# Final combine stage: expert-row pairs summed by an accumulating DMA in place of vector adds

A Trainium2 kernel in raw Bass, reviewed for correctness before it was run.

## The reference

~~~python
import numpy as np
import jax
import jax.numpy as jnp
def _softmax(x, axis=-1):
    return jax.nn.softmax(x, axis=axis)
def _gelu(x):
    return jax.nn.gelu(x, approximate=True)
def _silu(x):
    return jax.nn.silu(x)
def _sigmoid(x):
    return jax.nn.sigmoid(x)
def _layernorm(x, axis=-1, eps=1e-05):
    m = jnp.mean(x, axis=axis, keepdims=True)
    v = jnp.var(x, axis=axis, keepdims=True)
    return (x - m) / jnp.sqrt(v + eps)
def _scatter_add(tgt, idx, src, axis=0):
    return tgt.at[idx].add(src)
def _segment_sum(src, seg, n):
    return jax.ops.segment_sum(src, seg, n)
kernel_name = 'mk_sandwich_d1_jaxref_r4_e68805'
def setup_inputs(seed: int=0):
    np.random.seed(seed)
    _w = jnp.asarray
    def _L0_attn_setup():
        import jax, jax.numpy as jnp
        import numpy as np
        B, S, D = (2, 512, 256)
        H, DQ, DV = (16, 64, 64)
        key = jax.random.key(seed)
        k1, k2, k3, k4, k5 = jax.random.split(key, 5)
        scale = 0.02
        return {'x': jax.random.normal(k1, (B, S, D), dtype=jnp.float32), 'w_q': jax.random.normal(k2, (H, DQ, D), dtype=jnp.float32) * scale, 'w_k': jax.random.normal(k3, (H, DQ, D), dtype=jnp.float32) * scale, 'w_v': jax.random.normal(k4, (H, DV, D), dtype=jnp.float32) * scale, 'w_o': jax.random.normal(k5, (D, H * DV), dtype=jnp.float32) * scale}
    _L0_attn_in = _L0_attn_setup()
    def _L0_ffn_setup():
        import jax, jax.numpy as jnp
        import numpy as np
        HID = 256
        NH = 16
        NKV = 4
        HD = HID // NH
        E = 8
        TOPK = 2
        FFN = 512
        EPS = 1e-05
        THETA = 10000.0
        def _rmsnorm(x, w):
            var = jnp.mean(x * x, axis=-1, keepdims=True)
            return x * jax.lax.rsqrt(var + EPS) * w
        def _rope_tables(S):
            inv_freq = 1.0 / THETA ** (jnp.arange(0, HD, 2, dtype=jnp.float32) / HD)
            freqs = jnp.arange(S, dtype=jnp.float32)[:, None] * inv_freq[None, :]
            emb = jnp.concatenate([freqs, freqs], axis=-1)
            return (jnp.cos(emb), jnp.sin(emb))
        def _apply_rope(t, cos, sin):
            t1, t2 = jnp.split(t, 2, axis=-1)
            rot = jnp.concatenate([-t2, t1], axis=-1)
            return t * cos[None, :, None, :] + rot * sin[None, :, None, :]
        key = jax.random.key(seed)
        ks = jax.random.split(key, 6)
        B, S = (1, 512)
        x = jax.random.normal(ks[0], (B, S, HID), dtype=jnp.float32)
        wqkv = jax.random.normal(ks[1], ((NH + 2 * NKV) * HD, HID), dtype=jnp.float32) * 0.02
        wo = jax.random.normal(ks[2], (HID, NH * HD), dtype=jnp.float32) * 0.02
        gate_w = jax.random.normal(ks[3], (E, HID), dtype=jnp.float32) * 0.02
        w13 = jax.random.normal(ks[4], (E, 2 * FFN, HID), dtype=jnp.float32) * 0.02
        w2 = jax.random.normal(ks[5], (E, HID, FFN), dtype=jnp.float32) * 0.02
        return {'x': x, 'ln1_w': jnp.ones((HID,), jnp.float32), 'ln2_w': jnp.ones((HID,), jnp.float32), 'wqkv': wqkv, 'wo': wo, 'gate_w': gate_w, 'w13': w13, 'w2': w2}
    _L0_ffn_in = _L0_ffn_setup()
    _d = {'L0_attn_x': _L0_attn_in['x'], 'L0_attn_w_q': _L0_attn_in['w_q'], 'L0_attn_w_k': _L0_attn_in['w_k'], 'L0_attn_w_v': _L0_attn_in['w_v'], 'L0_attn_w_o': _L0_attn_in['w_o'], 'L0_ffn_ln1_w': _L0_ffn_in['ln1_w'], 'L0_ffn_ln2_w': _L0_ffn_in['ln2_w'], 'L0_ffn_wqkv': _L0_ffn_in['wqkv'], 'L0_ffn_wo': _L0_ffn_in['wo'], 'L0_ffn_gate_w': _L0_ffn_in['gate_w'], 'L0_ffn_w13': _L0_ffn_in['w13'], 'L0_ffn_w2': _L0_ffn_in['w2']}
    _x0 = _d['L0_attn_x']
    _d['L0_attn_x'] = jax.random.normal(jax.random.fold_in(jax.random.key(seed), 1), (4, 1024, 256), dtype=_x0.dtype)
    del _x0
    return _d
def reference(L0_attn_x, L0_attn_w_q, L0_attn_w_k, L0_attn_w_v, L0_attn_w_o, L0_ffn_ln1_w, L0_ffn_ln2_w, L0_ffn_wqkv, L0_ffn_wo, L0_ffn_gate_w, L0_ffn_w13, L0_ffn_w2):
    def _L0_attn_ref(x, w_q, w_k, w_v, w_o):
        import jax, jax.numpy as jnp
        import numpy as np
        B, S, D = (2, 512, 256)
        H, DQ, DV = (16, 64, 64)
        b, s, d = x.shape
        q = jnp.einsum('bsd,hqd->bhsq', x, w_q)
        k = jnp.einsum('bsd,hqd->bhsq', x, w_k)
        v = jnp.einsum('bsd,hvd->bhsv', x, w_v)
        scores = jnp.einsum('bhsq,bhtq->bhst', q, k)
        causal = jnp.triu(jnp.ones((s, s), dtype=bool), k=1)
        masked = jnp.where(causal, -jnp.inf, scores)
        dq = w_q.shape[1]
        weights = jax.nn.softmax(masked / jnp.sqrt(jnp.float32(dq)), axis=-1)
        out = jnp.einsum('bhst,bhtv->bhsv', weights, v)
        cat = out.transpose(0, 2, 1, 3).reshape(b, s, -1)
        return jnp.einsum('bsf,df->bsd', cat, w_o)
    def _L0_ffn_ref(x, ln1_w, ln2_w, wqkv, wo, gate_w, w13, w2):
        import jax, jax.numpy as jnp
        import numpy as np
        HID = 256
        NH = 16
        NKV = 4
        HD = HID // NH
        E = 8
        TOPK = 2
        FFN = 512
        EPS = 1e-05
        THETA = 10000.0
        def _rmsnorm(x, w):
            var = jnp.mean(x * x, axis=-1, keepdims=True)
            return x * jax.lax.rsqrt(var + EPS) * w
        def _rope_tables(S):
            inv_freq = 1.0 / THETA ** (jnp.arange(0, HD, 2, dtype=jnp.float32) / HD)
            freqs = jnp.arange(S, dtype=jnp.float32)[:, None] * inv_freq[None, :]
            emb = jnp.concatenate([freqs, freqs], axis=-1)
            return (jnp.cos(emb), jnp.sin(emb))
        def _apply_rope(t, cos, sin):
            t1, t2 = jnp.split(t, 2, axis=-1)
            rot = jnp.concatenate([-t2, t1], axis=-1)
            return t * cos[None, :, None, :] + rot * sin[None, :, None, :]
        B, S, _ = x.shape
        h = _rmsnorm(x, ln1_w)
        qkv = jnp.einsum('bsh,oh->bso', h, wqkv)
        q = qkv[..., :NH * HD].reshape(B, S, NH, HD)
        k = qkv[..., NH * HD:(NH + NKV) * HD].reshape(B, S, NKV, HD)
        v = qkv[..., (NH + NKV) * HD:].reshape(B, S, NKV, HD)
        cos, sin = _rope_tables(S)
        q = _apply_rope(q, cos, sin)
        k = _apply_rope(k, cos, sin)
        groups = NH // NKV
        k = jnp.repeat(k, groups, axis=2)
        v = jnp.repeat(v, groups, axis=2)
        scale = HD ** (-0.5)
        scores = jnp.einsum('bqhd,bkhd->bhqk', q, k) * scale
        causal = jnp.tril(jnp.ones((S, S), dtype=bool))
        scores = jnp.where(causal[None, None], scores, jnp.finfo(scores.dtype).min)
        probs = jax.nn.softmax(scores, axis=-1)
        attn = jnp.einsum('bhqk,bkhd->bqhd', probs, v).reshape(B, S, NH * HD)
        x = x + jnp.einsum('bso,ho->bsh', attn, wo)
        h = _rmsnorm(x, ln2_w).reshape(-1, HID)
        T = h.shape[0]
        logits = jnp.einsum('th,eh->te', h, gate_w)
        rprobs = jax.nn.softmax(logits.astype(jnp.float32), axis=-1)
        topw, topi = jax.lax.top_k(rprobs, TOPK)
        topw = topw / jnp.sum(topw, axis=-1, keepdims=True)
        wfull = jnp.zeros((T, E), jnp.float32).at[jnp.arange(T)[:, None], topi].set(topw)
        wfull = wfull.astype(h.dtype)
        out = jnp.zeros((T, HID), h.dtype)
        for e in range(E):
            w1 = w13[e, :FFN]
            w3 = w13[e, FFN:]
            g = jax.nn.silu(h @ w1.T) * (h @ w3.T)
            out = out + jnp.einsum('tf,hf->th', g, w2[e]) * wfull[:, e:e + 1]
        return x + out.reshape(B, S, HID)
    x = L0_attn_x
    x = x + _layernorm(_L0_attn_ref(_layernorm(x, axis=-1), L0_attn_w_q, L0_attn_w_k, L0_attn_w_v, L0_attn_w_o), axis=-1)
    x = x + _layernorm(_L0_ffn_ref(_layernorm(x, axis=-1), L0_ffn_ln1_w, L0_ffn_ln2_w, L0_ffn_wqkv, L0_ffn_wo, L0_ffn_gate_w, L0_ffn_w13, L0_ffn_w2), axis=-1)
    return x
_drawn_inputs = setup_inputs
def setup_inputs(seed=0):
    import zlib
    import numpy as np
    out = dict(_drawn_inputs(seed))
    spreads = {'L0_ffn_ln1_w': (1.0, 0.6), 'L0_ffn_ln2_w': (1.0, 0.6)}
    factors = {'L0_ffn_gate_w': 8.0, 'L0_ffn_w13': 7.027, 'L0_ffn_w2': 7.069}
    for name, (base, spread) in spreads.items():
        noise = np.random.default_rng([zlib.crc32(name.encode()), seed]).standard_normal(out[name].shape)
        drawn = base * np.exp(spread * noise) if base else spread * noise
        out[name] = jnp.asarray(drawn.astype(out[name].dtype))
    for name, factor in factors.items():
        out[name] = (out[name] * factor).astype(out[name].dtype)
    return out
~~~

## The kernel before

This version passed the check below.

Parts that the change does not touch are left out, as marked.

~~~python
from contextlib import ExitStack
import numpy as np
import concourse.bass as bass
from concourse import mybir
F32 = mybir.dt.float32
F32R = mybir.dt.float32r
BF16 = mybir.dt.bfloat16
ALU = mybir.AluOpType
ACT = mybir.ActivationFunctionType
AX = mybir.AxisListType
P = 128
BANK = 512
B, S, D = 4, 1024, 256
TOK = B * S
NT = TOK // P
KD = D // P
ST_N = S // P
EPS = 1e-5
NEG = -1e30
H1, DH1 = 16, 64
PAIRS = H1 // 2
UNITS = [(c, j) for c in range(S // BANK) for j in range((c + 1) * BANK // P)]
NU = len(UNITS)
LAST = [n for n, (c, j) in enumerate(UNITS) if j == (c + 1) * BANK // P - 1]
MAXU = [(i, c) for i in range(ST_N) for c in range(i * P // BANK + 1)]
# ... lines 26 to 29 left out
def normalise(nc, x, hold, sems):
    with ExitStack() as ctx:
        sb = lambda name, shape, dt=F32: ctx.enter_context(nc.sbuf_tensor(name, shape, dt))
        def sem(name):
            sems.append(nc.alloc_semaphore(name=name))
            return sems[-1]
        X = sb("n_x", [P, NT, D])
        XN = sb("n_xn", [P, 4, D])
# ... lines 38 to 45 left out
        T = [ctx.enter_context(nc.psum_tensor(f"n_T{i}", [P, KD, 2, P], F32)) for i in range(2)]
# ... lines 47 to 70 left out
        def _(dve):
            for i in range(4):
                dve.wait_ge(x_in[i], 16)
                for t in range(Q4 * i, Q4 * (i + 1)):
                    dve.bn_stats(stats[:, t, :], X[:, t, :]).then_inc(step, 1)
                base = (Q4 + 8) * i + Q4
                dve.wait_ge(step, base)
# ... lines 78 to 103 left out
        def _(pe):
            pe.wait_ge(id_set, 2)
            pe.sem_inc(turned, 2)
            with pe.Fori(0, NT // 4) as g:
                for k in range(2):
# ... lines 109 to 113 left out
                    last.then_inc(turned, 1)
def moments(dve, link, stats, mean2, diff, var):
    link(dve.tensor_tensor(mean2[:, :], stats[:, :, 1], stats[:, :, 4], ALU.add))
    link(dve.tensor_tensor(diff[:, :], stats[:, :, 1], stats[:, :, 4], ALU.subtract))
# ... lines 118 to 123 left out
MAXN = [(h, i, c) for first, c0 in ((True, 0), (False, 0), (False, 1)) for h in range(2) for i, c in MAXU
        if (i < BANK // P) == first and c == c0]
NMAX = len(MAXN)
MAX_BANKS1 = 3
MAX_COUNT = (3, 3, 2, 3, 3, 2, 2, 2, 2, 2, 0, 0)
MAX_SLOT = [list(range(sum(MAX_COUNT[:n]), sum(MAX_COUNT[:n + 1]))) for n in range(NU)]
# ... lines 130 to 132 left out
GROUPS = NU // 2
PV_SLOT = {2: 0, 4: 1, 6: 2, 8: 3, 10: 4}
RING = 5
ADDS = [n for n, (c, j) in enumerate(UNITS) if j > 0]
ADD_LAG = 2
SUM_SLOT = (7, 2)
TAKE_SLOT = (5, 1)
INVERT_SLOT = (10, 5)
NORM_SLOT = (2, 9)
WO_SLOT, WO_GROUPS = 7, ST_N // 2
FOLD = BANK // P
HALF = BANK // 2
SUM_ROWS = 32
def attention_one(nc, hold, w_pair, w_out, inv_rows):
    rows = hold.rearrange("p b k s -> p b (k s)").rearrange("p b (t d) -> p (b t) d", d=D)
    with ExitStack() as ctx:
        sb = lambda name, shape, dt=F32: ctx.enter_context(nc.sbuf_tensor(name, shape, dt))
        ps = lambda name, shape, dt=F32: ctx.enter_context(nc.psum_tensor(name, shape, dt))
        sem = lambda name: ctx.enter_context(nc.semaphore(name))
        xT = sb("a_xT", [P, KD, S])
        W = [sb(f"a_W{i}", [P, KD, 3, P]) for i in range(2)]
        Wo = sb("a_Wo", [P, PAIRS, D])
        QR = [[sb(f"a_QR{i}{h}", [P, S], F32R) for h in range(2)] for i in range(2)]
        KR = [[sb(f"a_KR{i}{h}", [P, S], F32R) for h in range(2)] for i in range(2)]
        QS = [[sb(f"a_QS{i}{h}", [DH1 + 1, S], F32R) for h in range(2)] for i in range(2)]
        KS = [[sb(f"a_KS{i}{h}", [DH1 + 1, S], F32R) for h in range(2)] for i in range(2)]
        V = [[sb(f"a_V{i}{h}", [P, ST_N, DH1]) for h in range(2)] for i in range(2)]
        cat = sb("a_cat", [P, PAIRS, S])
        U = [sb(f"a_U{c}", [P, BANK]) for c in range(2)]
# ... lines 162 to 173 left out
        SC = [ps(f"a_SC{h}", [P, BANK]) for h in range(2)]
        MX = [ps(f"a_MX{i}", [P, BANK]) for i in range(MAX_BANKS1)]
        O = ps("a_O", [P, BANK])
        PK = ps("a_PK", [P, BANK])
        PV = ps("a_PV", [P, BANK])
# ... lines 179 to 189 left out
        NA = len(ADDS)
# ... lines 191 to 193 left out
        N = B * PAIRS
        def run(eng, step, end=lambda: None):
            step(0, None, None, None, 1)
            step(1, 0, None, None, 0, begins=True)
# ... lines 198 to 204 left out
            end()
        def add(eng, n2, n, h):
            c, j = UNITS[n]
            a = first_col(c, j)
            if is_diag(c, j):
                eng.wait_ge(s["masked"], n2 * (2 * ST_N) + 2 * j + h + 1)
            else:
                eng.wait_ge(s["exp_done"], n2 * N2 + 2 * n + h + 3)
            if j == 1:
                eng.wait_ge(s["pv_done"], n2 * N2 + N2 + 2 * (n - 1) + h + 1)
            else:
                eng.wait_ge(added[h], n2 * NA + NA + ADDS.index(n))
            eng.tensor_tensor(acc[h][c][:, a:], acc[h][c][:, a:], buffer(n, h)[:, a:], ALU.add).then_inc(added[h], 1)
        def late_add(eng, n3, n2, n, h):
            if n3 is not None and n + NU - ADD_LAG < NU:
                add(eng, n3, n + NU - ADD_LAG, h)
# ... lines 221 to 296 left out
        def _(act):
# ... lines 298 to 315 left out
            def step(n0, n1, n2, n3, p, begins=False, wo=None):
                for n, (ch, j) in enumerate(UNITS):
# ... lines 318 to 329 left out
                    for h in range(2):
                        if n2 is not None:
# ... lines 332 to 335 left out
                            else:
# ... lines 337 to 339 left out
                                act.wait_ge(added[h], n2 * NA + NA + m + 1)
                            act.activation(buffer(n, h)[:, a:], SC[h][:, a:], ACT.Exp, scale=DH1 ** -0.5).then_inc(s["exp_done"], 1)
                        if n1 is not None and n == Q1_SLOT:
                            feed_q(n1, p, 1, h)
# ... lines 344 to 593 left out
GROUP = H2 // KV2
QK2 = (H2 + KV2) * DH2
QKV2 = QK2 + KV2 * DH2
Q_PARTS = (0, 0, 0, 1, 1, 2)
K_PARTS = (0, 1, 2, 0, 1, 0)
PARTS = len(Q_PARTS)
STACK = PARTS * DH2
HEADS2 = H2 + KV2
def counted(eng, sem, base):
    n = [0]
    def link(ins):
        n[0] += 1
        ins.then_inc(sem, 1)
        eng.wait_ge(sem, base + n[0])
    return link
def project_two(nc, x, hold, w_qkv, ln1, cos2, sin2, norm_z, shift_z, V2, stack_dram, sems):
    rows = hold.rearrange("p b k s -> p (b k s)").rearrange("p (t d) -> p t d", d=D)
    with ExitStack() as ctx:
        sb = lambda name, shape, dt=F32: ctx.enter_context(nc.sbuf_tensor(name, shape, dt))
        ps = lambda name, shape, dt=F32: ctx.enter_context(nc.psum_tensor(name, shape, dt))
        def sem(name):
            sems.append(nc.alloc_semaphore(name=name))
            return sems[-1]
        X = sb("p_x", [P, NT, D])
        Y = sb("p_y", [P, 4, D])
# ... lines 619 to 625 left out
        HN = [sb(f"p_hn{i}", [P, 2, D]) for i in range(2)]
        hT = [sb(f"p_hT{i}", [P, KD, 2, P]) for i in range(2)]
        T = [ps(f"p_T{i}", [P, KD, 2, P]) for i in range(2)]
# ... lines 629 to 631 left out
        QKV = [ps(f"p_QKV{i}", [P, BANK]) for i in range(4)]
# ... lines 633 to 639 left out
        NR = NT // 2
        def pairs(eng, step):
            step(0, 0)
            with eng.Fori(0, NR // 2 - 1) as u:
# ... lines 644 to 686 left out
        def tile_of(t, n, k):
            return t[:, bass.ds(n, 1), :].rearrange("p a d -> p (a d)")
        @block.vector
        def _(dve):
            sm = {k: v[:, :] for k, v in small.items()}
            for t in range(NT):
                dve.bn_stats(stats[:, t, :], rows[:, t, :]).then_inc(s["step"], 1)
            dve.wait_ge(s["step"], NT)
            link = counted(dve, s["step"], NT)
            moments(dve, link, stats, small["mean2"], small["diff"], small["var"])
            dve.sem_inc(s["var_ready"], 1)
            dve.wait_ge(s["std_ready"], 1)
            link(dve.reciprocal(sm["scale"], sm["std"]))
            link(dve.scalar_tensor_tensor(out=sm["shift"], in0=sm["mean2"], scalar=-0.5, in1=sm["scale"],
                                          op0=ALU.mult, op1=ALU.mult))
            dve.sem_inc(s["var_ready"], 1)
            dve.sem_inc(s["y_used"], 4)
            base = NT + 8
            for i in range(4):
                dve.wait_ge(x_in[i], 16)
                for f in range(2 * i, 2 * i + 2):
# ... lines 708 to 710 left out
                    for t in range(4 * f, 4 * f + 4):
                        dve.wait_ge(s["y_used"], t + 5)
                        dve.bn_stats(stats[:, t, :], rows[:, t, :]).then_inc(s["step"], 1)
            dve.wait_ge(s["step"], base + NT)
            link = counted(dve, s["step"], base + NT)
            moments(dve, link, stats, small["mean2"], small["diff"], small["var"])
            dve.sem_inc(s["var_ready"], 1)
            dve.wait_ge(s["std_ready"], 2)
# ... lines 719 to 736 left out
            def narrow(r, p):
                for u in range(2):
                    t = r * 2 + u
                    dve.tensor_scalar(HN[p][:, u, :], tile_of(rows, t, 0),
                                      small["hscale"][:, bass.ds(t, 1)], small["hshift"][:, bass.ds(t, 1)],
                                      ALU.mult, ALU.add).then_inc(s["hn_ready"], 1)
            def cross(t, i):
# ... lines 744 to 746 left out
                C = cos[:, bass.ds(t % ST_N, 1), :].to_broadcast([P, HEADS2, DH2])
                qk = QKV[i][:, 0:QK2].rearrange("p (h d) -> p h d", d=DH2)
                X4 = crs[i][:, :].rearrange("p (h d) -> p h d", d=DH2)
                half = DH2 // 2
                dve.tensor_tensor(rot[i][:, :].rearrange("p (h d) -> p h d", d=DH2), qk, C, ALU.mult).then_inc(s["crossed"], 1)
                for a in range(2):
                    dve.tensor_tensor(X4[:, :, a * half:(a + 1) * half], qk[:, :, (1 - a) * half:(2 - a) * half],
                                      sin[:, bass.ds(t % ST_N, 1), a * half:(a + 1) * half].to_broadcast([P, HEADS2, half]),
                                      ALU.mult).then_inc(s["crossed"], 1)
            def rest(t, i):
# ... lines 757 to 775 left out
        def _(act):
            act.wait_ge(s["var_ready"], 1)
            act.activation(small["std"][:, :], small["var"][:, :], ACT.Sqrt).then_inc(s["std_ready"], 1)
            act.wait_ge(s["var_ready"], 2)
            for t in range(NT):
                act.wait_ge(s["y_used"], t + 1)
                act.activation(Y[:, t % 4, :], rows[:, t, :], ACT.Identity, scale=small["scale"][:, t:t + 1],
                               bias=small["shift"][:, t:t + 1]).then_inc(s["y_ready"], 1)
            for n in range(2):
                act.wait_ge(s["var_ready"], 3 + n)
                act.activation(small["std"][:, :], small["var"][:, :], ACT.Sqrt).then_inc(s["std_ready"], 1)
            act.wait_ge(s["w_in"], 64)
            act.wait_ge(s["ones_set"], 1)
            act.sem_inc(s["v_copied"], 4)
            def feed(r, p):
                act.wait_ge(s["turned"], r + 1)
                for kt in range(KD):
                    act.activation(hT[p][:, kt, :, :], T[p][:, kt, :, :], ACT.Copy, scale=ln[:, kt:kt + 1]).then_inc(s["hT_ready"], 1)
            def values(t, i):
                act.wait_ge(s["qkv_ready"], t + 1)
# ... lines 796 to 859 left out
TRAIL = 2
STACK_SLOTS = (0, 3, 8, 12, 16)
MAX_START = 6
TAKE2 = (24, 8)
HALF_MAX = (16, NU2)
TURN_SLOTS = (MAX_START + 20, MAX_START + 3)
SCORE_BANKS, MAX_BANKS = 3, 3
OUT_SLOTS = (16 + LAG2 + 5, LAG2 + 3)
MAX_AT = {k: [n for n in range(NU2) if n + MAX_START == k] for k in range(MAX_START + NU2)}
SHARED = [x for k in range(NU2) for x in [("stack", n) for n, at in enumerate(STACK_SLOTS) if at == k]
          + [("max", u) for u in MAX_AT.get(k, ())] + [("late", u) for u in MAX_AT.get(k + NU2, ())]]
def share_banks():
    free, last, bank = [0] * MAX_BANKS, [-1] * MAX_BANKS, {}
    for m, x in enumerate(SHARED):
        b = min(range(MAX_BANKS), key=lambda i: (max(free[i], m), last[i]))
        bank[x], last[b] = b, m
        free[b] = m + (STACK_HOLD if x[0] == "stack" else MAX_HOLD)
    return bank
STACK_HOLD, MAX_HOLD = 5, 2
SHARED_BANK = share_banks()
SHARED_USES = [sum(SHARED_BANK[x] == b for x in SHARED) for b in range(MAX_BANKS)]
LATE_USES = [sum(SHARED_BANK[x] == b and x[0] == "late" for x in SHARED) for b in range(MAX_BANKS)]
def used_so_far(n1, n2, x):
    bank = SHARED_BANK[x]
    mine = [y[0] for y in SHARED[:SHARED.index(x)] if SHARED_BANK[y] == bank]
    if n2 is None:
        return LATE_USES[bank] + len(mine) - mine.count("late")
    if n1 is None:
        return (n2 + 1) * SHARED_USES[bank] + mine.count("late")
    return n1 * SHARED_USES[bank] + len(mine)
def attention_two(nc, stack_dram, V2, A2):
    with ExitStack() as ctx:
        sb = lambda name, shape, dt=F32: ctx.enter_context(nc.sbuf_tensor(name, shape, dt))
        ps = lambda name, shape, dt=F32: ctx.enter_context(nc.psum_tensor(name, shape, dt))
        sem = lambda name: ctx.enter_context(nc.semaphore(name))
        stk = [sb(f"b_stk{i}", [P, ST_N, GROUP + 1, STACK], BF16) for i in range(2)]
        V = [sb(f"b_V{i}", [P, ST_N, 2 * DH2]) for i in range(2)]
        Q = [sb(f"b_Q{i}", [STACK + 2, 2, GROUP, BANK], BF16) for i in range(2)]
        K = [sb(f"b_K{i}", [STACK + 2, S], BF16) for i in range(2)]
        probs = [sb(f"b_P{i}", [P, BANK]) for i in range(RING2)]
        OT = [sb(f"b_OT{i}", [P, BANK]) for i in range(2)]
# ... lines 901 to 908 left out
        SC = [ps(f"b_SC{i}", [P, BANK]) for i in range(SCORE_BANKS)]
        MX = [ps(f"b_MX{i}", [P, BANK]) for i in range(MAX_BANKS)]
        O = ps("b_O", [P, BANK])
        SM = ps("b_SM", [P, BANK])
        TR = [m[0:STACK, :].bitcast(BF16) for m in MX]
# ... lines 914 to 920 left out
        block = ctx.enter_context(nc.Block())
        def run(eng, step):
            step(0, None, None, 0)
            step(1, 0, None, 1)
# ... lines 925 to 929 left out
        def _(pool):
# ... lines 931 to 938 left out
            def step(n1, n2, n3, p):
                if n2 is None:
                    return
                for k, (c, j, h) in enumerate(UNITS2):
                    if is_diag(c, j):
# ... lines 944 to 978 left out
        def _(act):
# ... lines 980 to 985 left out
            def step(n1, n2, n3, p):
                for k, (c, j, h) in enumerate(UNITS2):
                    if n2 is not None:
# ... lines 989 to 991 left out
                        act.activation(probs[k % RING2][:, a:], SC[k % SCORE_BANKS][:, a:], ACT.Exp,
                                       scale=DH2 ** -0.5).then_inc(s["exp_done"], 1)
                        if k == TAKE2[0]:
                            turn_out(n2, 0)
# ... lines 996 to 1008 left out
        def _(dve):
# ... lines 1010 to 1047 left out
            def turn(n, c):
                dve.wait_ge(s["turn_ready"], n * 2 + c + 1)
                dve.wait_ge(minus_in[c], n * 32 + 1)
                T = SM[0:GROUP * ST_N // 2, 0:P]
# ... lines 1052 to 1176 left out
EXPERTS, FFN = 8, 512
KF = FFN // P
SLOTS = (2 * TOK + EXPERTS * (P - 1)) // P
SLOTS += SLOTS % 2
HOT = 8
BATCHES = 2 * NT // HOT
U32 = mybir.dt.uint32
DUMP = 2 * TOK
EARLY_REST, EARLY_ROUNDED = 3, 7
def round_w13(act, W13, W13R, e):
    return act.activation(W13R[:, e, :, :].rearrange("p k f -> p (k f)"), W13[:, e, :, :].rearrange("p k f -> p (k f)"), ACT.Copy)
def rest_of(eng, W13, W13R, W13S, e):
    whole, rounded, rest = [w[:, e, :, :].rearrange("p k f -> p (k f)") for w in (W13, W13R, W13S)]
    return eng.tensor_tensor(rest, whole, rounded.bitcast(F32), ALU.subtract)
def route(nc, hold, norm_z, shift_z, A2, scratch, w_out, ln2, w_gate, h_rows, share_rows, source, target, expert_of, W13, W13R, W13S,
          w13, w13_in, rounded, rest_by_pool, W2, w2, w2_in):
    rows = hold.rearrange("p b k s -> p (b k s)").rearrange("p (t d) -> p t d", d=D)
    with ExitStack() as ctx:
        sb = lambda name, shape, dt=F32: ctx.enter_context(nc.sbuf_tensor(name, shape, dt))
        ps = lambda name, shape, dt=F32: ctx.enter_context(nc.psum_tensor(name, shape, dt))
        sem = lambda name: ctx.enter_context(nc.semaphore(name))
        places = iter(range(0, (EARLY_ROUNDED - EXPERTS // 2) * KD * 2 * FFN, 2 * D))
        def borrow(rearranged, **sizes):
            at = next(places)
            return scratch[:, at:at + 2 * D].rearrange(rearranged, **sizes)
        last_expert = scratch[:, (EARLY_ROUNDED - EXPERTS // 2) * KD * 2 * FFN:]
        cut = [0]
        def borrow_late(words):
            cut[0] += words
            return last_expert[:, cut[0] - words:cut[0]]
        Wo = borrow("p (k d) -> p k d", d=D)
        Wg = sb("r_Wg", [P, KD, EXPERTS])
# ... lines 1209 to 1213 left out
        HN = [borrow("p (a d) -> p a d", d=D) for i in range(2)]
        hT = [borrow("p (k a q) -> p k a q", a=2, q=P) for i in range(2)]
        gT = [borrow("p (k a q) -> p k a q", a=2, q=P) for i in range(2)]
        Z = [sb(f"r_Z{i}", [P, 2, D]) for i in range(2)]
# ... lines 1218 to 1229 left out
        smalls = W2.rearrange("p e k d -> p (e k d)")[:, 0:7 * NT * EXPERTS].rearrange("p (a t e) -> p a t e", a=7, e=EXPERTS)
        small = {k: smalls[:, i, :, :] for i, k in enumerate(("a", "b", "first", "second", "sa", "sb", "pos"))}
        count = sb("r_count", [P, NT, EXPERTS], BF16)
        col = {k: sb(f"r_c_{k}", [P, NT]) for k in ("m1", "m2", "top", "e")}
# ... lines 1234 to 1245 left out
        T = [ps(f"r_T{i}", [P, KD, 2, P]) for i in range(2)]
        T2 = [ps(f"r_T2{i}", [P, KD, 2, P]) for i in range(2)]
        Y = [ps(f"r_Y{i}", [P, 2, D]) for i in range(2)]
        CT = [ps(f"r_CT{i}", [P, BANK]) for i in range(2)]
        names = ("w_in", "consts", "turned", "hT_ready", "y_ready", "x2_ready", "z_ready", "summed", "var_ready", "std_ready",
                 "h_ready", "h_turned", "gT_ready", "lg_ready", "lg_copied", "step", "counted", "prefix_ready", "gap_ready", "share_ready",
                 "lane_set", "slot_set", "own_named", "order_named0", "order_named1", "hot_used", "none_set", "share_set",
# ... lines 1253 to 1257 left out
        def tile_of(t, n):
            return t[:, bass.ds(n, 1), :].rearrange("p a d -> p (a d)")
        def pair_of(t, n):
            return t[:, bass.ds(n * 2, 2), :]
        NR = NT // 2
        NG = NR // 2
# ... lines 1264 to 1402 left out
        def _(act):
            act.wait_ge(s["w_in"], 48)
            act.activation(square[:, 0:KD], ln[:, :], ACT.Square).then_inc(s["summed"], 1)
            def feed(g):
                for i in range(2):
# ... lines 1408 to 1410 left out
            def spread(g):
                for i in range(2):
                    r = g * 2 + i
                    act.wait_ge(s["x2_ready"], r + 3)
                    for u in range(2):
                        act.wait_ge(s["summed"], r * 2 + u + 1)
                        act.activation(square[:, :], tile_of(A2, r * 2 + u), ACT.Square,
                                       accum_out=total[:, bass.ds(r * 2 + u, 1)]).then_inc(s["summed"], 1)
                act.wait_ge(s["var_ready"], g + 1)
                act.activation(std[:, bass.ds(g * 4, 4)], total[:, bass.ds(g * 4, 4)], ACT.Sqrt).then_inc(s["std_ready"], 1)
            def feed_normed(g):
                for i in range(2):
                    act.wait_ge(s["h_turned"], g * 2 + i + 3)
                    act.wait_ge(s["lg_ready"], g * 2 + i + 1)
                    for kt in range(KD):
                        act.activation(gT[i][:, kt, :, :], T2[i][:, kt, :, :], ACT.Copy,
                                       scale=ln[:, kt:kt + 1]).then_inc(s["gT_ready"], 1)
            def keep_logits(g):
                for i in range(2):
# ... lines 1430 to 1456 left out
            for m in range(BATCHES):
# ... lines 1458 to 1461 left out
                act.activation(named[m % 2][:, :, 1, :], slot_hot[m % 2][:, :, :], ACT.Copy,
                               scale=own[:, k:k + 1]).then_inc(s["own_named"], 1)
                if m % 2 == 0:
                    for t in range(HOT):
                        act.activation(named[0][:, t, 0, :], slot_hot[0][:, t, :], ACT.Copy,
                                       scale=float(t0 + t + 1)).then_inc(s["order_named0"], 1)
        @block.vector
        def _(dve):
# ... lines 1470 to 1473 left out
            def first(g):
# ... lines 1475 to 1486 left out
                four = bass.ds(g * 4, 4)
                dve.wait_ge(s["summed"], g * 4 + 5)
                dve.tensor_scalar(total[:, four], total[:, four], 1.0 / D, EPS, ALU.mult, ALU.add).then_inc(s["var_ready"], 1)
                dve.wait_ge(s["std_ready"], g * 2 + 1)
# ... lines 1491 to 1503 left out
            dve.wait_ge(s["consts"], 10 + EXPERTS)
            v = {k: x[:, :, :] for k, x in small.items()}
            c = {k: x[:, :] for k, x in col.items()}
            L = logits[:, :, :]
            def wide(x):
                return x.rearrange("p (t a) -> p t a", a=1).to_broadcast([P, NT, EXPERTS])
            def best(scores, out, peak):
                link(dve.tensor_reduce(peak, scores, AX.X, ALU.max))
# ... lines 1512 to 1565 left out
            def hot(of, k, t0, table, wide):
                return (table.rearrange("p (a n) -> p a n", a=1).to_broadcast([P, HOT, wide]),
                        of[:, k, t0:t0 + HOT].rearrange("p (t a) -> p t a", a=1).to_broadcast([P, HOT, wide]))
            for m in range(BATCHES):
# ... lines 1570 to 1589 left out
ROWS_HELD = 5
def experts(nc, h_rows, share_rows, done_rows, source, target, W13, W13R, W13S, rounded, rest_by_pool, W2, w2_in, ln2, expert_of, spare):
    with ExitStack() as ctx:
        sb = lambda name, shape, dt=F32: ctx.enter_context(nc.sbuf_tensor(name, shape, dt))
        ps = lambda name, shape, dt=F32: ctx.enter_context(nc.psum_tensor(name, shape, dt))
        ln = sb("e_ln", [P, KD])
        ident = sb("e_ident", [P, P])
        G = [sb(f"e_G{i}", [P, D]) for i in range(ROWS_HELD)]
# ... lines 1598 to 1603 left out
        T = ps("e_T", [P, KD, P])
        GU = [[ps(f"e_GU{i}{k}", [P, BANK]) for k in range(2)] for i in range(2)]
        AT = ps("e_AT", [P, BANK])
        Y = [ps(f"e_Y{i}", [P, BANK]) for i in range(2)]
        names = ("ln_in", "consts", "turned", "hR_ready", "hS_ready", "gu_ready", "gated", "act_ready", "at_ready", "actT_ready",
                 "y_ready", "y_copied", "folded", "rest_by_dve")
        s = dict(zip(names, spare))
        rows_in, share_in, stored = [spare[len(names) + 2 * i:len(names) + 2 * i + 2] for i in range(3)]
        block = ctx.enter_context(nc.Block())
        @block.sync
# ... lines 1614 to 1649 left out
        def _(pe):
# ... lines 1651 to 1658 left out
            def up(n, e):
# ... lines 1660 to 1662 left out
                i = n % 2
                for half in range(2):
                    terms = [(hR, W13R, kt) for kt in range(KD)] + [(hR, W13S, kt) for kt in range(KD)] + [(hS, W13R, kt) for kt in range(KD)]
                    for x, (h, w, kt) in enumerate(terms):
                        last = pe.matmul(GU[i][half][:, :], h[:, kt, :],
                                         w[:, bass.ds(e, 1), kt, half * FFN:(half + 1) * FFN].rearrange("p a f -> p (a f)"),
                                         start=(x == 0), stop=(x == len(terms) - 1))
                    last.then_inc(s["gu_ready"], 1)
# ... lines 1671 to 1685 left out
            def expert(n):
                return pe.value_load(expert_of[0:1, n:n + 1], min_val=0, max_val=EXPERTS - 1)
            turn(0)
            pe.wait_ge(rounded, EXPERTS)
# ... lines 1690 to 1706 left out
        def _(act):
# ... lines 1708 to 1710 left out
            def feed(n):
                act.wait_ge(s["turned"], n + 1)
                for kt in range(KD):
                    act.activation(hR[:, kt, :], T[:, kt, :], ACT.Copy, scale=ln[:, kt:kt + 1]).then_inc(s["hR_ready"], 1)
            def silu(n):
                act.wait_ge(s["gu_ready"], n * 2 + 1)
# ... lines 1717 to 1719 left out
            def rows(n):
                act.wait_ge(share_in[n % 2], 16 * (n // 2 + 1))
                act.wait_ge(s["y_ready"], n + 1)
                if n >= 2:
                    act.wait_ge(stored[n % 2], 16 * (n // 2))
                act.activation(out[n % 2][:, :], Y[n % 2][:, 0:D], ACT.Copy, scale=share[:, n, 0:1]).then_inc(s["y_copied"], 1)
            for n in range(2):
                feed(n)
# ... lines 1728 to 1730 left out
                rows(n - 2)
                silu(n)
            for n in range(SLOTS - 2, SLOTS):
                rows(n)
        @block.vector
        def _(dve):
            for e in range(EARLY_REST, EXPERTS):
                dve.wait_ge(rounded, e + 1)
                rest_of(dve, W13, W13R, W13S, e).then_inc(s["rest_by_dve"], 1)
            dve.wait_ge(s["ln_in"], 16)
            def remainder(n):
                dve.wait_ge(s["hR_ready"], KD * (n + 1))
                for kt in range(KD):
                    dve.scalar_tensor_tensor(out=hS[:, kt, :], in0=T[:, kt, :], scalar=ln[:, kt:kt + 1],
                                             in1=hR[:, kt, :].bitcast(F32), op0=ALU.mult,
                                             op1=ALU.subtract).then_inc(s["hS_ready"], 1)
            def gated(n):
                dve.wait_ge(s["act_ready"], n + 1)
                dve.wait_ge(s["gu_ready"], n * 2 + 2)
                dve.tensor_tensor(gate[:, :], gate[:, :], GU[n % 2][1][:, :], ALU.mult).then_inc(s["gated"], 1)
            def turned_act(n):
                dve.wait_ge(s["at_ready"], n + 1)
                dve.tensor_copy(act_T[:, :, :].rearrange("p k q -> p (k q)"), AT[:, :]).then_inc(s["actT_ready"], 1)
            def fold(n):
                dve.wait_ge(s["y_copied"], n + 1)
                dve.scalar_tensor_tensor(out=out[n % 2][:, :], in0=G[n % ROWS_HELD][:, :], scalar=share[:, n, 1:2], in1=out[n % 2][:, :],
                                         op0=ALU.mult, op1=ALU.add).then_inc(s["folded"], 1)
            remainder(0)
            gated(0)
            remainder(1)
            turned_act(0)
            gated(1)
            for m in range(1, SLOTS - 1):
                remainder(m + 1)
                turned_act(m)
                fold(m - 1)
                gated(m + 1)
            fold(SLOTS - 2)
            turned_act(SLOTS - 1)
            fold(SLOTS - 1)
def combine(nc, hold, done_rows, out, spare):
    rows = hold.rearrange("p b k s -> p (b k s)").rearrange("p (t d) -> p t d", d=D)
    with ExitStack() as ctx:
        sb = lambda name, shape, dt=F32: ctx.enter_context(nc.sbuf_tensor(name, shape, dt))
        sem = lambda name: ctx.enter_context(nc.semaphore(name))
        E = sb("c_E", [P, NT, 2, D])
        stats = sb("c_stats", [P, NT, 6])
        small = {k: sb(f"c_{k}", [P, NT]) for k in ("mean2", "diff", "var", "std", "scale", "shift")}
        Y = [sb(f"c_Y{i}", [P, D]) for i in range(4)]
        fetched = spare[0:4]
        s = dict(zip(("mixed", "step", "var_ready", "std_ready", "y_ready", "row_ready"), spare[4:]))
        s["stored"] = sem("c_stored")
        block = ctx.enter_context(nc.Block())
        done = done_rows[0:DUMP, :].rearrange("(t p k) d -> p t k d", p=P, k=2)
        def fetch(eng, i, half):
            eng.dma_start(E[:, 8 * i + 4 * half:8 * i + 4 * half + 4, :, :],
                          done[:, 8 * i + 4 * half:8 * i + 4 * half + 4, :, :]).then_inc(fetched[i], 16)
        Q4 = NT // 4
        def part(name, i):
            return small[name][:, Q4 * i:Q4 * (i + 1)]
        @block.vector
        def _(dve):
            dve.sem_inc(s["row_ready"], 1)
            for i in range(4):
                dve.wait_ge(fetched[i], 32)
                for t in range(Q4 * i, Q4 * (i + 1)):
                    dve.tensor_tensor(E[:, t, 0, :], E[:, t, 0, :], E[:, t, 1, :], ALU.add).then_inc(s["mixed"], 1)
                for t in range(Q4 * i, Q4 * (i + 1)):
                    dve.wait_ge(s["mixed"], t + 1)
                    dve.bn_stats(stats[:, t, :], E[:, t, 0, :]).then_inc(s["step"], 1)
                base = (Q4 + 8) * i + Q4
                dve.wait_ge(s["step"], base)
                link = counted(dve, s["step"], base)
                moments(dve, link, stats[:, Q4 * i:Q4 * (i + 1), :], part("mean2", i), part("diff", i), part("var", i))
                dve.sem_inc(s["var_ready"], 1)
                dve.wait_ge(s["std_ready"], i + 1)
                link(dve.reciprocal(part("scale", i), part("std", i)))
                link(dve.scalar_tensor_tensor(out=part("shift", i), in0=part("mean2", i), scalar=-0.5, in1=part("scale", i),
                                              op0=ALU.mult, op1=ALU.mult))
                dve.sem_inc(s["var_ready"], 1)
        @block.gpsimd
        def _(pool):
            for t in range(NT):
                pool.wait_ge(s["y_ready"], t + 1)
                pool.tensor_tensor(rows[:, t, :], Y[t % 4][:, :], rows[:, t, :], ALU.add).then_inc(s["row_ready"], 1)
        @block.scalar
        def _(act):
            act.sem_inc(s["row_ready"], 3)
            for i in range(4):
                act.wait_ge(s["var_ready"], 2 * i + 1)
                act.activation(part("std", i), part("var", i), ACT.Sqrt).then_inc(s["std_ready"], 1)
                act.wait_ge(s["var_ready"], 2 * i + 2)
                for t in range(Q4 * i, Q4 * (i + 1)):
                    act.wait_ge(s["row_ready"], t + 1)
                    act.activation(Y[t % 4][:, :], E[:, t, 0, :], ACT.Identity, scale=small["scale"][:, t:t + 1],
                                   bias=small["shift"][:, t:t + 1]).then_inc(s["y_ready"], 1)
        @block.sync
        def _(sp):
            for i in range(4):
                if i:
                    sp.wait_ge(fetched[i - 1], 32)
                for half in range(2):
                    fetch(sp, i, half)
            o = out.rearrange("(t p) d -> p t d", p=P)
            for i in range(8):
                sp.wait_ge(s["row_ready"], 4 * i + 8)
                sp.dma_start(o[:, 4 * i:4 * i + 4, :], rows[:, 4 * i:4 * i + 4, :]).then_inc(s["stored"], 16)
            sp.wait_ge(s["stored"], 16 * 8)
def layer(nc, x, w_pair, w_out1, w_qkv2, w_out2, ln1, ln2, w_gate, w13, w2, cos2, sin2, out):
    nc.disable_value_cache = True
    stack_dram = nc.dram_tensor("stack_rows", [NT, P, HEADS2 * STACK], BF16, kind="Internal").ap()
    h_rows = nc.dram_tensor("h_rows", [TOK, D], F32, kind="Internal").ap()
    inv_rows = nc.dram_tensor("inv_rows", [2, 2, BANK], F32, kind="Internal").ap()
    done_rows = nc.dram_tensor("done_rows", [DUMP + P, D], F32, kind="Internal").ap()
    share_rows = nc.dram_tensor("share_rows", [DUMP + P, 2], F32, kind="Internal").ap()
    with ExitStack() as ctx:
        sb = lambda name, shape, dt=F32: ctx.enter_context(nc.sbuf_tensor(name, shape, dt))
        hold = sb("hold", [P, B, KD, S])[:, :, :, :]
        norm_z, shift_z = sb("norm_z", [P, NT])[:, :], sb("shift_z", [P, NT])[:, :]
        sems = []
        normalise(nc, x, hold, sems)
        attention_one(nc, hold, w_pair, w_out1, inv_rows)
        source, target = sb("source", [P, SLOTS], U32)[:, :], sb("target", [P, SLOTS], U32)[:, :]
        expert_of = sb("expert_of", [1, SLOTS], mybir.dt.int32)[:, :]
        large_at = nc.sbuf_base
        large = sb("large", [P, EXPERTS * KD * 2 * FFN])
        A2 = large[:, 0:NT * D].rearrange("p (t d) -> p t d", d=D)
        V2 = large[:, NT * D:NT * D + TOK].rearrange("p (b k t d) -> p b k t d", k=KV2, t=ST_N, d=2 * DH2)
        with ExitStack() as inner:
            project_two(nc, x, hold, w_qkv2, ln1, cos2, sin2, norm_z, shift_z, V2, stack_dram, sems)
            attention_two(nc, stack_dram, V2, A2)
        W13R = nc.alloc_sbuf_tensor_at("W13R", [P, EXPERTS, KD, 2 * FFN], F32R, offset=large_at)[:, :, :, :]
        nc.clear_and_free_semaphores(sems)
        spare = [nc.alloc_semaphore(name=f"c_spare{i}", num=m.num) for i, m in enumerate(sems)]
        with ExitStack() as inner:
            W13_at = nc.sbuf_base
            W13 = inner.enter_context(nc.sbuf_tensor("W13", [P, EXPERTS, KD, 2 * FFN], F32))[:, :, :, :]
            W13S = nc.alloc_sbuf_tensor_at("W13S", [P, EXPERTS, KD, 2 * FFN], F32R, offset=W13_at)[:, :, :, :]
            w13_in = inner.enter_context(nc.semaphore("w13_in"))
            rounded = inner.enter_context(nc.semaphore("w13_rounded"))
            rest_by_pool = inner.enter_context(nc.semaphore("w13_rest_by_pool"))
            W2 = inner.enter_context(nc.sbuf_tensor("W2", [P, EXPERTS, KF, D], F32))[:, :, :, :]
            w2_in = inner.enter_context(nc.semaphore("w2_in"))
            route(nc, hold, norm_z, shift_z, A2, large[:, NT * D:], w_out2, ln2, w_gate, h_rows, share_rows, source, target,
                  expert_of, W13, W13R, W13S, w13, w13_in, rounded, rest_by_pool, W2, w2, w2_in)
            experts(nc, h_rows, share_rows, done_rows, source, target, W13, W13R, W13S, rounded, rest_by_pool, W2, w2_in, ln2, expert_of,
                    spare[12:])
        combine(nc, hold, done_rows, out, spare)
def kernel(**inputs):
    import concourse.bacc as bacc
    from concourse.bass_utils import run_bass_kernel_spmd as run
    a = {k: np.asarray(v) for k, v in inputs.items()}
    def turned(w, cols=None):
        return np.ascontiguousarray(w.T.reshape(w.shape[1] // P, P, w.shape[0]).transpose(1, 0, 2))
    f = np.float32
    inv_freq = (f(1) / np.power(f(10000.0), np.arange(0, DH2, 2, dtype=f) / f(DH2))).astype(f)
# ... lines 1887 to 1906 left out
    args = {k: nc.dram_tensor(f"in_{k}", v.shape, mybir.dt.from_np(v.dtype), kind="ExternalInput").ap()
            for k, v in arrays.items()}
    out = nc.dram_tensor("out_rows", (TOK, D), F32, kind="ExternalOutput").ap()
    layer(nc, out=out, **args)
    r = run(nc, [{f"in_{k}": v for k, v in arrays.items()}], core_ids=[0])
    return r.results[0]["out_rows"].reshape(B, S, D)
~~~

## The change

The combine stage must add the two expert outputs of every token before the last layer norm. The new version loads the first output of each pair into a half-sized `E` from the sync queue, then has a GpSimd-issued DMA add the second output with `accum_op=ALU.add`. VectorE no longer does the 32 pair adds and goes straight to `bn_stats` on each quarter. One `summed` semaphore per quarter tells VectorE that the accumulate has landed.

~~~diff
--- before.py
+++ after.py
@@ -1772,33 +1772,29 @@
     rows = hold.rearrange("p b k s -> p (b k s)").rearrange("p (t d) -> p t d", d=D)
     with ExitStack() as ctx:
         sb = lambda name, shape, dt=F32: ctx.enter_context(nc.sbuf_tensor(name, shape, dt))
         sem = lambda name: ctx.enter_context(nc.semaphore(name))
-        E = sb("c_E", [P, NT, 2, D])
+        E = sb("c_E", [P, NT, D])
         stats = sb("c_stats", [P, NT, 6])
         small = {k: sb(f"c_{k}", [P, NT]) for k in ("mean2", "diff", "var", "std", "scale", "shift")}
         Y = [sb(f"c_Y{i}", [P, D]) for i in range(4)]
-        fetched = spare[0:4]
+        fetched, summed = spare[0:4], spare[12:16]
         s = dict(zip(("mixed", "step", "var_ready", "std_ready", "y_ready", "row_ready"), spare[4:]))
         s["stored"] = sem("c_stored")
         block = ctx.enter_context(nc.Block())
         done = done_rows[0:DUMP, :].rearrange("(t p k) d -> p t k d", p=P, k=2)
-        def fetch(eng, i, half):
-            eng.dma_start(E[:, 8 * i + 4 * half:8 * i + 4 * half + 4, :, :],
-                          done[:, 8 * i + 4 * half:8 * i + 4 * half + 4, :, :]).then_inc(fetched[i], 16)
+        def part_of(t, i, k):
+            return t[:, Q4 * i:Q4 * (i + 1), k, :]
         Q4 = NT // 4
         def part(name, i):
             return small[name][:, Q4 * i:Q4 * (i + 1)]
         @block.vector
         def _(dve):
             dve.sem_inc(s["row_ready"], 1)
             for i in range(4):
-                dve.wait_ge(fetched[i], 32)
+                dve.wait_ge(summed[i], 16)
                 for t in range(Q4 * i, Q4 * (i + 1)):
-                    dve.tensor_tensor(E[:, t, 0, :], E[:, t, 0, :], E[:, t, 1, :], ALU.add).then_inc(s["mixed"], 1)
-                for t in range(Q4 * i, Q4 * (i + 1)):
-                    dve.wait_ge(s["mixed"], t + 1)
-                    dve.bn_stats(stats[:, t, :], E[:, t, 0, :]).then_inc(s["step"], 1)
+                    dve.bn_stats(stats[:, t, :], E[:, t, :]).then_inc(s["step"], 1)
                 base = (Q4 + 8) * i + Q4
                 dve.wait_ge(s["step"], base)
                 link = counted(dve, s["step"], base)
                 moments(dve, link, stats[:, Q4 * i:Q4 * (i + 1), :], part("mean2", i), part("diff", i), part("var", i))
@@ -1809,8 +1805,11 @@
                                               op0=ALU.mult, op1=ALU.mult))
                 dve.sem_inc(s["var_ready"], 1)
         @block.gpsimd
         def _(pool):
+            for i in range(4):
+                pool.wait_ge(fetched[i], 16)
+                pool.dma_start(E[:, Q4 * i:Q4 * (i + 1), :], part_of(done, i, 1), accum_op=ALU.add).then_inc(summed[i], 16)
             for t in range(NT):
                 pool.wait_ge(s["y_ready"], t + 1)
                 pool.tensor_tensor(rows[:, t, :], Y[t % 4][:, :], rows[:, t, :], ALU.add).then_inc(s["row_ready"], 1)
         @block.scalar
@@ -1821,17 +1820,16 @@
                 act.activation(part("std", i), part("var", i), ACT.Sqrt).then_inc(s["std_ready"], 1)
                 act.wait_ge(s["var_ready"], 2 * i + 2)
                 for t in range(Q4 * i, Q4 * (i + 1)):
                     act.wait_ge(s["row_ready"], t + 1)
-                    act.activation(Y[t % 4][:, :], E[:, t, 0, :], ACT.Identity, scale=small["scale"][:, t:t + 1],
+                    act.activation(Y[t % 4][:, :], E[:, t, :], ACT.Identity, scale=small["scale"][:, t:t + 1],
                                    bias=small["shift"][:, t:t + 1]).then_inc(s["y_ready"], 1)
         @block.sync
         def _(sp):
             for i in range(4):
                 if i:
-                    sp.wait_ge(fetched[i - 1], 32)
-                for half in range(2):
-                    fetch(sp, i, half)
+                    sp.wait_ge(fetched[i - 1], 16)
+                sp.dma_start(E[:, Q4 * i:Q4 * (i + 1), :], part_of(done, i, 0)).then_inc(fetched[i], 16)
             o = out.rearrange("(t p) d -> p t d", p=P)
             for i in range(8):
                 sp.wait_ge(s["row_ready"], 4 * i + 8)
                 sp.dma_start(o[:, 4 * i:4 * i + 4, :], rows[:, 4 * i:4 * i + 4, :]).then_inc(s["stored"], 16)
~~~

## The check

The check is the build for the chip, then a run in the instruction-level simulator with its race detector on. The run must end, and the outputs must be finite and agree with the reference within bounds. The ways it can end:

A. it passes
B. a data race: two accesses to the same memory (SBUF, PSUM or DRAM) that nothing orders, a PSUM bank conflict among them
C. a semaphore race: a wait that different increments can meet, or an increment or clear that is not ordered with a wait and can change what the wait sees
D. deadlock or hang: instructions wait on each other for ever, whether the build finds the cycle, the simulator stops, or the run times out
E. NaN or inf turns up in an output or on the way
F. wrong values: finite, but they differ from the reference by more than the check allows
G. a read of memory that was never written or still holds another tile's data, or an access out of bounds
H. the build refuses the kernel: no space, an operand or instruction that the hardware rules do not allow, or a check of the builder such as low-precision accumulation
I. the chip stops the program with an error

## The review, before the run

**Semaphores behind `summed` (least trusted).** `fetched, summed = spare[0:4], spare[12:16]` takes four handles from the full `spare` list.
- `layer` passes `spare[12:]` to `experts`. There `s = dict(zip(names, spare))` binds 14 names, and `rows_in, share_in, stored` take the next six. So `experts` owns `spare[12]` to `spare[31]`.
- The old `combine` used `spare[0:4]` plus six handles from `spare[4:]`, indices 0 to 9. It never met the ones `experts` used.
- The new slice is exactly `ln_in`, `consts`, `turned` and `hR_ready` of `experts`.

The only clear shown is `nc.clear_and_free_semaphores(sems)`, which runs before `route`. Nothing visible resets these handles between `experts` and `combine`. Their values on entry:
- `spare[12]` (`ln_in`): `experts` waits for 16, so it holds at least 16.
- `spare[13]` (`consts`): probably a few setup increments; its increments are in omitted lines.
- `spare[14]` (`turned`): `act.wait_ge(s["turned"], n + 1)` runs up to SLOTS. (8192 + 1016) // 128 = 71, rounded up to 72, so it holds 72.
- `spare[15]` (`hR_ready`): KD increments per slot, 2 × 72 = 144.

VectorE's `dve.wait_ge(summed[i], 16)` is therefore already true on entry for i = 0, 2 and 3. For i = 1, a small leftover from `consts` could also let a hardware wait pass before all 16 DMA engines report.

**Consequence for `E`.** VectorE has no other wait on the fetch; the old `dve.wait_ge(fetched[i], 32)` is gone. At block start it does `sem_inc`, passes the stale wait and issues `bn_stats(stats[:, 0, :], E[:, 0, :])`. Meanwhile SP issues `sp.dma_start(E[:, Q4 * i:Q4 * (i + 1), :], ...)`. DMA fixed cost is about 2 µs, so the read comes before the data. Neither the SP write nor the later Pool accumulate is ordered with that read.

The ACT reads of `E[:, t, :]` depend only on VectorE's `var_ready` and on `row_ready`, so they inherit the hole.

`E` starts at the freed `W13` address (32 KiB per partition inside the old 64 KiB). The bytes were written earlier, so the likely report is an unordered access rather than a never-written read. Without a detector the statistics would come from old weight remainders and the values would be wrong.

**Semaphore race as an alternative.** The earlier increments lie in the previous block, before this wait, and deterministically satisfy it for i = 0. The memory conflict on `E` is the more direct finding.

**Fetch and accumulate order.** Pool waits `fetched[i] >= 16` before the accumulate, and each `fetched[i]` now gets one +16. SP's wait of 16 on the previous quarter matches. Safe.

**Shapes and dtype.** `part_of(done, i, k)` is [128, 8, 256] and `E[:, Q4*i:Q4*(i+1), :]` has the same shape, all fp32. `Q4` is assigned before `part_of` is called. The destination names each element once. Safe.

**Accumulate engine.** The Trainium skill's page on DMA bandwidth and descriptors allows accumulation during DMA only from GpSimd, and this code issues it there. Runs are 1 KiB, 1024 per quarter. No refusal expected.

**Deadlock.** Pool's four fetch waits depend only on SP, which issues all four loads before waiting on `row_ready`. ACT stalls at four `Y` slots until Pool starts its adds. No cycle.

**Other counts.** `step` still advances 8 + 8 per quarter, matching `base = (Q4 + 8) * i + Q4`. `mixed` is now unused. `row_ready` starts at 1 + 3 and the output waits are unchanged. Safe.

**Numerics.** One fp32 add per element, as before.

**DRAM.** `done_rows` is complete before this block, as in the passing version.

Chances: A 3%, B 75%, C 10%, D 1%, E 1%, F 4%, G 3%, H 2%, I 1%.

Forecast: B.

## The result

The version read memory that it had not written, or went out of bounds.

~~~text
RuntimeError: Attempt to read data for sbuf tensor c_E (id: 198) accessed memory that's potentially conflicting with
  - W13S_33713 (line 1866, 
~~~

## The repair

A later version passed the same check. Against the failing version:

~~~diff
--- before.py
+++ after.py
@@ -1771,19 +1771,19 @@
 def combine(nc, hold, done_rows, out, spare):
     rows = hold.rearrange("p b k s -> p (b k s)").rearrange("p (t d) -> p t d", d=D)
     with ExitStack() as ctx:
         sb = lambda name, shape, dt=F32: ctx.enter_context(nc.sbuf_tensor(name, shape, dt))
         sem = lambda name: ctx.enter_context(nc.semaphore(name))
         E = sb("c_E", [P, NT, D])
         stats = sb("c_stats", [P, NT, 6])
         small = {k: sb(f"c_{k}", [P, NT]) for k in ("mean2", "diff", "var", "std", "scale", "shift")}
         Y = [sb(f"c_Y{i}", [P, D]) for i in range(4)]
-        fetched, summed = spare[0:4], spare[12:16]
+        fetched, summed = spare[0:4], spare[32:36]
         s = dict(zip(("mixed", "step", "var_ready", "std_ready", "y_ready", "row_ready"), spare[4:]))
         s["stored"] = sem("c_stored")
         block = ctx.enter_context(nc.Block())
         done = done_rows[0:DUMP, :].rearrange("(t p k) d -> p t k d", p=P, k=2)
         def part_of(t, i, k):
             return t[:, Q4 * i:Q4 * (i + 1), k, :]
         Q4 = NT // 4
         def part(name, i):
             return small[name][:, Q4 * i:Q4 * (i + 1)]
~~~

## Why

**The fault.** `fetched, summed = spare[0:4], spare[12:16]` gives VectorE four completion semaphores that the previous stage owned, at least three of which it has already raised past 15. `layer` calls `experts` with `spare[12:]`. There, `names` holds 14 names, followed by three pairs for `rows_in`, `share_in` and `stored`, so `experts` owns `spare[12]` to `spare[31]`. The new `summed` is therefore the old `ln_in`, `consts`, `turned` and `hR_ready`.

The shown clear, `nc.clear_and_free_semaphores(sems)`, comes before `route` and `experts`. No shown line clears the handles again before `combine`.

**Order of events.**
1. In `experts`, VectorE passes `dve.wait_ge(s["ln_in"], 16)`, so `spare[12]` is at least 16 when that stage ends.
2. In `combine`, `dve.wait_ge(summed[0], 16)` is the same semaphore and the same threshold. It passes at once.
3. VectorE issues `dve.bn_stats(stats[:, t, :], E[:, t, :])` with t = 0. The load `sp.dma_start(E[:, Q4 * i:Q4 * (i + 1), :], part_of(done, i, 0))` has not landed, and the accumulate that follows it has not run.
4. `E` is a new tensor over old bytes. The inner stack that held `W13` has closed, and `W13S` lay at the same offset, `W13_at`. `W13S` takes 8 × 2 × 1024 × 4 bytes, 64 KiB per partition. `E` takes 32 × 256 × 4 bytes, 32 KiB, which falls inside it.
5. The simulator refuses a read of bytes that still belong to an earlier tensor. Its message names `c_E` as the tensor read and `W13S` as the conflicting one.

The overlap is not the fault by itself. The earlier version also placed `c_E` after the closed inner stack, at twice the size, and passed, because every read waited for `fetched[i]` to reach 32.

Two of the other aliases are also stale. `turned` must reach at least 72, one per slot, and `hR_ready` at least 144, two per slot. How high `consts` stood is in lines left out.

**The repair.** The only changed line is `fetched, summed = spare[0:4], spare[32:36]`. Index 32 is the first one past the range that `experts` uses, and `route` is not given `spare` at all. These semaphores were cleared and, in the lines shown, then left alone, so only the accumulating DMA raises them. `wait_ge(summed[i], 16)` now means that quarter i has been loaded and added, since Pool itself waits for `fetched[i]`.

ACT's reads of `E[:, t, :]` follow `var_ready`, which follows that wait, so they are ordered too. This cures the fault; it does not merely silence the check.

**What has nothing to do with it.** The smaller `E`, `part_of`, `accum_op=ALU.add` from GpSimd, the threshold of 16 in place of 32, and the direct `bn_stats` all stand unchanged in the passing version.

**Not settled.** The message is cut off. It does not show which instruction read, or whether more conflicting tensors were listed. That it was the first `bn_stats` is inferred from the code.

## On a chip

Yes: VectorE would pass the stale wait and take at least its first statistics from leftover remainders of the expert weights before the load and the accumulate had landed, so the output would be wrong with no error required. This rests on the code, and on the Trainium skill's page "DMA: Bandwidth & Descriptors", which asks that a DMA's semaphore be dedicated and be 0 at its first use, and gives a DMA a fixed cost of about 2 µs. No chip run is shown.

## The review in hindsight

The review named the cause and chose another letter, B at 75% against 3% for G. The deciding work was right: it counted 14 names plus six handles from `spare[12:]`, matched `summed` to `ln_in`, and saw that the first wait was already met.

The step that went wrong is "The bytes were written earlier, so the likely report is an unordered access rather than a never-written read." It took written bytes to be readable bytes, and narrowed G to memory that had never been written. G also covers a read of another tile's data.

The review already had what was needed: `E` placed in the freed `W13` region, and no write to `c_E` before the premature read. `W13S = nc.alloc_sbuf_tensor_at("W13S", ..., offset=W13_at)` gives those bytes a different owner. A first read through a new tensor laid over bytes that an earlier tensor wrote, ahead of its own first write, is a stale-owner read, whatever a race detector might also say about the DMA that comes later.

## What to carry to other kernels

When a change takes more handles from a shared semaphore list, write out the index range that every earlier user holds, and find the clear that stands between them; a semaphore left at 16 makes a later wait for 16 empty. The Trainium skill's page "DMA: Bandwidth & Descriptors" asks for a dedicated semaphore that is 0 at its first DMA use. If such a wait guards the first read of a buffer laid over freed memory, the simulator may report the earlier tensor's bytes.
